# A change to a kernel

A Trainium2 kernel in raw Bass. Each change is traced through the code before it is run; then its result is given, and at the end why.

## The inputs

From the reference program:

~~~python
kernel_name = 'mk_vit_tower_d1_tok_img768_r4_e8acd8'
~~~

The reference program's inputs, by name, type and shape:

~~~text
x: float32 [64, 3, 224, 224]
L0_tok_freq_weight_h: float32 [16]
L0_tok_freq_weight_w: float32 [9]
L0_tok_proj_w: float32 [192, 432]
L0_tok_proj_b: float32 [192]
L0_tok_cls_token: float32 [1, 1, 192]
L0_tok_position_embeddings: float32 [1, 197, 192]
L0_attn_A_re: float32 [192, 64]
L0_attn_A_im: float32 [192, 64]
L0_attn_B_mat: float32 [192, 64]
L0_attn_C_mat: float32 [192, 64]
L0_attn_delta: float32 [192]
L0_ffn_router_w: float32 [192, 8]
L0_ffn_w_gate: float32 [8, 192, 192]
L0_ffn_w_up: float32 [8, 192, 192]
L0_ffn_w_down: float32 [8, 192, 192]
L0_ffn_ws_gate: float32 [192, 768]
L0_ffn_ws_up: float32 [192, 768]
L0_ffn_ws_down: float32 [768, 192]
L0_ffn_sg_w: float32 [192, 1]
L0_ffn_sg_b: float32 [1]
~~~

## The kernel

This version passes the check below. Parts that the changes do not touch are left out, as marked.

~~~python
from contextlib import ExitStack
import numpy as np
import concourse.bass as bass
from concourse import mybir
F32 = mybir.dt.float32
F16 = mybir.dt.float16
U32 = mybir.dt.uint32
ALU = mybir.AluOpType
ACT = mybir.ActivationFunctionType
B, C, IMG, P = 64, 3, 224, 16
SIDE = IMG // P
NPATCH = SIDE * SIDE
# ... lines 13 to 45 left out
NBLK = NTOK // BT + 1
# ... lines 47 to 74 left out
MIN_UNITS = -(-2 * NTOK // UNIT)
STRAIGHT = MIN_UNITS - 2
# ... lines 77 to 79 left out
NLAID = NBLK + 1
# ... lines 81 to 150 left out
def load_toeplitz(queue, pairs, tile, n, landed):
    at, step = n * CG * RW, (2 * RW, CG // 2)
    for first, last, width in BANDS:
        queue.dma_start(tile[first:last, :, :, 0:width].rearrange("p q c t w -> p (q c) (t w)"),
                        bass.AP(pairs.tensor, at + 2 * (SKIP + 1 + first),
                                [(2, last - first), step, (1, 2 * width)])).then_inc(landed, 16)
    queue.dma_start(tile[HALF:HALF + 1].rearrange("p q c t w -> p (q c) (t w)"),
                    bass.AP(pairs.tensor, at + 2 * SKIP, [(RW * D, 1), step, (1, 2 * TC)])).then_inc(landed, 16)
def embed(nc, io, u, area, taps, pairs, resid, mixed, consts, early_in, row_out, yc, spare, weights):
    with ExitStack() as ctx:
# ... lines 161 to 198 left out
        add = sb("add", [HALF, 2, D])
# ... lines 200 to 460 left out
        def _(dve):
# ... lines 462 to 511 left out
            def chain(at):
# ... lines 513 to 546 left out
                if at == 7:
# ... lines 548 to 550 left out
                    dve.sem_inc(s["powers_ready"], 1)
# ... lines 552 to 613 left out
            dve.sem_inc(s["add_ready"], 1)
# ... lines 615 to 683 left out
                load(n)
            for n in range(2):
                load_weights(sp, io, weights, n)
            sp.wait_ge(row_out, 16 * 4)
        @block.tensor
        def _(pe):
            for n in range(NCG):
                if n < HG:
                    tile = early[n % NEARLY]
                    pe.wait_ge(early_in[n % NEARLY], 16 * BAND_DMAS * (n // NEARLY + 1))
                else:
                    tile = t[n % NTAP]
                    pe.wait_ge(t_in[n % NTAP], 16 * BAND_DMAS * ((n - HG) // NTAP + 1))
                for bank, (done, used) in enumerate(((conv0, y0), (conv1, y1))):
                    if n >= 2:
                        pe.wait_ge(used, n - 1)
                    for c in range(2 * bank, 2 * bank + 2):
                        col = (c % 2) * TC
                        for q in range(2):
                            o = ps[q * B:(q + 1) * B, 2 * (n % 2) + bank, col:col + TC]
                            nc.tensor.matmul(o, u[0:HALF + 1, 0, :, channel(n, q, c)], tile[:, q, c // 2, ::-1, c % 2],
                                             start=True, stop=False)
                        for q in range(2):
                            o = ps[q * B:(q + 1) * B, 2 * (n % 2) + bank, col + HALF:col + TC]
                            last = nc.tensor.matmul(o, u[0:HALF, 1, :, channel(n, q, c)],
                                                    tile[0:HALF, q, c // 2, ::-1, c % 2][:, 0:HALF],
                                                    start=False, stop=True)
                    last.then_inc(done, 1)
        def out_view(n, bank):
            at = n % HG * CQ + 2 * bank
            return y[n // HG][:, :, at:at + 2].rearrange("p l c -> p c l")
        def sums(n, bank):
            return ps[:, 2 * (n % 2) + bank, 0:2 * TC].rearrange("p (c l) -> p c l", c=2)
        @block.scalar
        def _(act):
            for n in range(NCG):
                if n == HG:
                    act.wait_ge(y0, HG)
                    act.wait_ge(y1, HG)
                    store_mixed(act, y[0], mixed, 0, block_stored, 0, FIRST_IMAGES)
                act.wait_ge(conv0, n + 1)
                nc.scalar.mul(out_view(n, 0), sums(n, 0), 1.0 / SCALE).then_inc(y0, 1)
            act.wait_ge(y0, NCG)
            act.wait_ge(y1, NCG)
            store_mixed(act, y[1], mixed, 1, block_stored, 0, BLOCK_IMAGES)
            store_mixed(act, y[1], mixed, 1, y_stored, BLOCK_IMAGES, FIRST_IMAGES)
        @block.vector
        def _(dve):
            for tile in t:
                clear_corners(nc, tile)
            for n in range(NCG):
                dve.wait_ge(conv1, n + 1)
                nc.vector.tensor_scalar(out_view(n, 1), sums(n, 1), 1.0 / SCALE, None, ALU.mult).then_inc(y1, 1)
def weight_pieces():
    cuts = [n * W_SHARED // 4 for n in range(4)] + [W_SHARED + e * W_EXPERT for e in range(E + 1)]
    return [(lo, hi - lo) for lo, hi in zip(cuts, cuts[1:])]
def load_weights(queue, io, weights, n):
    at, width = weight_pieces()[n]
    queue.dma_start(weights["stage"][n % 2][:, 0:width], io["w_all"][:, at:at + width]).then_inc(weights["in"][n % 2], 16)
def load_constants(nc, io, ctx):
    def sb(name, shape, dt=F32):
        return ctx.enter_context(nc.sbuf_tensor(name, shape, dt))
    k = {"w_r": sb("wrf", [128, 2, E + 1]),
         "ident": sb("ident", [128, 128], F16),
         "tri": sb("tri", [128, 128], F16),
         "iota": sb("iota", [128, NT, E]),
         "sgb": sb("sgb", [128, NT, E + 1]),
         "ids": sb("ids", [128, (NBLK + 1) * NT], U32),
         "ctab": sb("ctab", [128, table_fields()[1]]),
         "in": ctx.enter_context(nc.semaphore("const_in"))}
    return k
def feed_forward(nc, io, spare, area, block_stored, y_stored, weights, resid, mixed, routed, out, consts):
    with ExitStack() as ctx:
        t = {"w": [ctx.enter_context(nc.sbuf_tensor(f"ffn_w_{n}", [128, W_COLS], F16)) for n in ("hi", "lo")],
             "ident": consts["ident"],
             "units": ctx.enter_context(nc.sbuf_tensor("units", [128, 3, NU], U32)),
             "expert": ctx.enter_context(nc.sbuf_tensor("expert", [128, NU], F32)),
             "pairs": ctx.enter_context(nc.sbuf_tensor("pairs", [128, 1], U32)),
             "xt": [ctx.enter_context(nc.sbuf_tensor(f"xt{i}", [128, 3, BT], F16)) for i in range(XR)],
             "alpha": [ctx.enter_context(nc.sbuf_tensor(f"alpha{i}", [128, NT], F32)) for i in range(XR)],
# ... lines 764 to 770 stand in the diff
    return NT if b < NBLK - 1 else LAST_NT if b == NBLK - 1 else 0
def shared_weights(t):
    w = t["w"]
    wa = [x[:, 0:2 * HS].rearrange("p (k h) -> p k h", k=2) for x in w]
    wb = [x[:, 2 * HS:4 * HS].rearrange("p (k h) -> p k h", k=2) for x in w]
    wd = [x[:, 4 * HS:W_SHARED].rearrange("p (m d) -> p m d", m=NSH) for x in w]
    return wa, wb, wd
def sums_of(t, b, nt):
    n = b * NT
    part = 0 if n < OWN else 1 if n < OWN + SPARE else 2
    at = n - (0, OWN, OWN + SPARE)[part]
    return t["sums"][part][:, at:at + nt]
def shared_expert(nc, io, t, late, spare, area, block_stored, y_stored, weights, resid, mixed, routed, out, consts):
    with ExitStack() as ctx:
        def sb(name, shape, dt=F32):
            return ctx.enter_context(nc.sbuf_tensor(name, shape, dt))
        def sem(name):
            return ctx.enter_context(nc.semaphore(name))
        w, ident = t["w"], t["ident"]
        wa, wb, wd = shared_weights(t)
        xt, alpha = t["xt"], t["alpha"]
        wr = [sb(f"wr_{n}", [128, 2, E + 1], F16) for n in ("hi", "lo")]
        wrf, tri, ids, ctab = (consts[n] for n in ("w_r", "tri", "ids", "ctab"))
        ones = sb("ones", [128, 128], F16)
        fields, _ = table_fields()
        def const(name, shape="p n -> p n", **kw):
            at, n = fields[name]
            return ctab[:, at:at + n].rearrange(shape, **kw)
        valid, far = (const(n, "p (k t) -> p k t", k=2) for n in ("valid", "far"))
        iota, sgb = consts["iota"], consts["sgb"]
        mhalf = sb("mhalf2", [128, NT, 1])
        eps = sb("eps2", [128, NT, 1])
        pieces = weight_pieces()
        stage = weights["stage"]
        staged = weights["in"]
        FIRST_STAGED, STAGES_FROM = 4, 6
        def staged_at(p):
            n = p - STAGES_FROM + FIRST_STAGED
            return n if FIRST_STAGED <= n < len(pieces) else None
        NR = 3
        hin = [sb(f"hin{i}", [128, NT, D]) for i in range(2)]
        yin = [sb(f"yin{i}", [128, NT, D]) for i in range(2)]
        st = sb("st2", [128, NT, 6])
        mv = sb("mv2", [128, NT, 2])
        ve = sb("ve2", [128, NT, 1])
        rs = sb("rs2", [128, NT, 1])
        nm = sb("nm2", [128, NT, 1])
        nb = sb("nb2", [128, NT, 1])
        xn = sb("xn", [128, NT, D])
        rows_w = [sb(f"rows_w{i}", [128, NT, RX // 2], U32) for i in range(NR)]
        xs = [x[:].bitcast(F16)[:, :, 0:XW] for x in rows_w]
        words = [x[:, :, XW // 2:RX // 2] for x in rows_w]
        fill = stage[0][:, 0:NT * RX // 2].bitcast(U32).rearrange("p (t d) -> p t d", t=NT)
        lg = sb("lg", [128, NT, E + 1])
        m8 = sb("m8", [128, NT, 8])
        ix = sb("ix", [128, NT, 8], U32)
        ixf = sb("ixf", [128, NT, 2])
        z = sb("z", [128, NT, 2])
        th = sb("th", [128, NT, 2])
        gb = sb("gb", [128, NT, 2])
        hot = sb("hot", [128, 2, NT, E])
        both = sb("both", [128, NT, E])
        oh = sb("oh", [128, NT + 1, E], F16)
        carry = sb("carry", [128, 1])
        base = sb("base", [128, E])
        rank = sb("rank", [128, NT, E])
        pick = sb("pick", [128, 2, NT, E])
        slotf = sb("slotf", [128, 2, NT])
        slot = [sb(f"slot{i}", [128, 2, NT], U32) for i in range(NR)]
        base_u = sb("base_u", [128, E], U32)
        count = sb("count", [128, E])
        table_at = NT * RX // 2
        over = stage[0][:, table_at:table_at + E * NBLK].rearrange("p (e b) -> p e b", e=E)
        units = sb("units_of", [128, E])
        table_at += E * NBLK
        starts = stage[0][:, table_at:table_at + (E + 1) * E].rearrange("p (a e) -> p a e", e=E)
        start = sb("start", [128, E + 1])
        jump = sb("jump", [128, E + 1])
        ge, gj = (stage[1][:, i * NU * (E + 1):(i + 1) * NU * (E + 1)].rearrange("p (u e) -> p u e", u=NU)
                  for i in range(2))
# ... lines 851 to 864 left out
        names = ("spare_out", "area_out", "oh_ready", "rank_ps", "ranks_read", "slots_ready", "last_block",
                 "sent0", "sent1", "sent2", "carried", "table", "fill_clear", "fill_ready", "base_ready", "fillers", "stage_hi", "stage_lo", "wrf_hi", "wr_ready", "memsets",
                 "rows_in0", "rows_in1", "h2_ready", "stats_ready", "mv_ready", "nm_ready", "ve_ready", "rs_ready", "nb_ready", "xn_ready",
                 "xhi_ready", "xlo_ready", "xt_ps", "xt_0", "xt_a", "lg_ps", "lg_ready", "route", "th_ready",
                 "g_ps", "u_ps", "sg_ready", "hf_ready",
                 "hh_ready", "hl_ready", "down", "out_ready")
# ... lines 871 to 882 left out
        def turn(p):
# ... lines 884 to 888 left out
        def _(sp):
# ... lines 890 to 907 left out
            def lay(b):
                if b < NOW:
                    sp.wait_ge(s["out_ready"], 2 * (b + 1))
# ... lines 911 to 913 left out
                if b < NBLK - 1:
                    sp.dma_start(rows(out, b, NT), sums).then_inc(late["laid"], 16)
                else:
                    at = (NBLK - 1) * BT
                    mid = LAST_START + 128
                    sp.dma_start(out[at:mid], sums[at - LAST_START:128, 0]).then_inc(late["laid"], 16)
                    sp.dma_start(out[mid:NTOK].rearrange("(t p) d -> p t d", p=128),
                                 sums[:, 1:]).then_inc(late["laid"], 16)
# ... lines 922 to 955 left out
        def _(pe):
# ... lines 957 to 985 left out
            def up(c):
                b, m = divmod(c, NSH)
                if c >= 2:
                    pe.wait_ge(s["hf_ready"], c - 1)
                for k, (ps, done) in enumerate(((psg, "g_ps"), (psu, "u_ps"))):
# ... lines 991 to 996 left out
            def down(c):
                b, m = divmod(c, NSH)
                pe.wait_ge(s["hl_ready"], c + 1)
                for t in range(NT):
                    if m == 0 and t % 2 == 0 and b:
                        pe.wait_ge(s["out_ready"], 2 * (b - 1) + t // 2 + 1)
# ... lines 1003 to 1009 left out
                last.then_inc(s["down"], 1)
# ... lines 1011 to 1016 left out
            def body(p, at, n):
                for i in range(n):
                    c = at + i
                    up(c)
                    if i == turn(p):
# ... lines 1022 to 1024 left out
                    if c >= 2:
                        down(c - 2)
# ... lines 1027 to 1031 left out
            for c in (NSH * NOW - 2, NSH * NOW - 1):
                down(c)
        @block.scalar
        def _(act):
# ... lines 1036 to 1065 left out
            def silu(c):
                act.wait_ge(s["g_ps"], c + 1)
                if c >= 2:
                    act.wait_ge(s["hf_ready"], c - 1)
                nc.scalar.activation(sg[c % 2][:], psg[:, c % 2], ACT.Silu, scale=1.0 / SCALE).then_inc(s["sg_ready"], 1)
            def high(c):
                act.wait_ge(s["hf_ready"], c + 1)
                if c >= 2:
                    act.wait_ge(s["down"], c - 1)
                nc.scalar.copy(hh[c % 2][:], hf[c % 2][:]).then_inc(s["hh_ready"], 1)
# ... lines 1076 to 1104 left out
        def _(pool):
# ... lines 1106 to 1126 left out
            def send(b, t):
                q = b % NR
                if t == 0:
# ... lines 1130 to 1132 left out
                    nc.gpsimd.tensor_tensor(carry[:], eps[:, 0], eps[:, 0], ALU.add).then_inc(s["carried"], 1)
# ... lines 1134 to 1161 left out
        def _(dve):
# ... lines 1163 to 1252 left out
            def unit_table():
                k = [1]
                def step(ins):
                    k[0] += 1
                    ins.then_inc(s["table"], 1)
                    dve.wait_ge(s["table"], k[0])
                X = mybir.AxisListType.X
                nc.vector.tensor_copy(base_u[:], base[:]).then_inc(s["base_ready"], 1)
                step(nc.vector.tensor_tensor(count[:], base[:], const("cap"), ALU.subtract))
                step(nc.vector.tensor_tensor(over, count[:].unsqueeze(2).to_broadcast([128, E, NBLK]),
                                             const("thr").unsqueeze(1).to_broadcast([128, E, NBLK]), ALU.is_gt))
                step(nc.vector.tensor_reduce(units[:], over, op=ALU.add, axis=X))
                step(nc.vector.tensor_tensor(starts, units[:].unsqueeze(1).to_broadcast([128, E + 1, E]),
                                             const("below", "p (a e) -> p a e", e=E), ALU.mult))
                step(nc.vector.tensor_reduce(start[:], starts, op=ALU.add, axis=X))
                nc.vector.tensor_copy(jump[:, 0:1], const("starts")[:, 0:1])
                step(nc.vector.scalar_tensor_tensor(out=jump[:, 1:E + 1], in0=units[:], scalar=-float(UNIT),
                                                    in1=const("starts")[:, 1:E + 1], op0=ALU.mult, op1=ALU.add))
                shape = [128, NU, E + 1]
                step(nc.vector.tensor_tensor(ge[:], const("unit").unsqueeze(2).to_broadcast(shape),
# ... lines 1273 to 1280 left out
                nc.vector.scalar_tensor_tensor(out=rowf[:], in0=const("unit"), scalar=float(UNIT), in1=rowf[:],
# ... lines 1282 to 1286 left out
                step(nc.vector.tensor_tensor(pairs2[:], start[:, E:E + 1].to_broadcast([128, NU // 2]),
                                             const("even"), ALU.is_gt))
# ... lines 1289 to 1291 left out
            def hidden(c):
                i = c % 2
                dve.wait_ge(s["sg_ready"], c + 1)
                dve.wait_ge(s["u_ps"], c + 1)
                if c >= 2:
                    dve.wait_ge(s["hl_ready"], c - 1)
                nc.vector.scalar_tensor_tensor(out=hf[i][:], in0=psu[:, i], scalar=1.0 / SCALE, in1=sg[i][:],
                                               op0=ALU.mult, op1=ALU.mult).then_inc(s["hf_ready"], 1)
            def low(c):
                dve.wait_ge(s["hh_ready"], c + 1)
                nc.vector.tensor_tensor(hl[c % 2][:], hf[c % 2][:], hh[c % 2][:],
                                        ALU.subtract).then_inc(s["hl_ready"], 1)
            def token_out(b):
                dve.wait_ge(s["down"], NSH * (b + 1))
                for i in range(NT):
# ... lines 1307 to 1310 left out
                    if i % 2:
                        last.then_inc(s["out_ready"], 1)
            nc.vector.tensor_copy(base[:], const("cap")).then_inc(s["table"], 1)
            dve.wait_ge(s["table"], 1)
# ... lines 1315 to 1327 left out
            def body(p, at, n):
                r = p + 1
                for i in range(n):
                    c = at + i
                    hidden(c)
                    if i == turn(p):
# ... lines 1334 to 1342 left out
                    if i == turn(p):
# ... lines 1344 to 1357 left out
def routed_experts(nc, t, late, weights, routed, out):
    with ExitStack() as ctx:
        def sb(name, shape, dt=F32):
            return ctx.enter_context(nc.sbuf_tensor("unit_" + name, shape, dt))
        w, ident = t["w"], t["ident"]
        H1 = HE - 128
        XB = 4
        BEHIND = 5
        xt = [sb(f"xtu{i}", [128, 3, UNIT], F16) for i in range(XB)]
        token = [sb(f"token{i}", [128, NT], U32) for i in range(2)]
        words = sb("words", [128, NU * NT, 4], U32)
        gates = [sb(f"gates{i}", [128, NT]) for i in range(2)]
        gate1 = sb("gate_part", [128, NT])
        sg0, sg1 = (weights["stage"][0][:, i * UNIT:(i + 1) * UNIT] for i in range(2))
        h0 = [sb(f"h0_{i}", [128, UNIT]) for i in range(2)]
        h1 = [sb(f"h1_{i}", [128, UNIT]) for i in range(2)]
        h0h = [sb(f"h0h{i}", [128, UNIT], F16) for i in range(2)]
        h0l = [sb(f"h0l{i}", [128, UNIT], F16) for i in range(2)]
        h1s = [sb(f"h1s{i}", [128, UNIT], F16) for i in range(2)]
        const = sb("const", [128, 1])
        carry = sb("carry", [128, 1])
        y = [sb(f"yu{i}", [128, NT, D]) for i in range(2)]
        psg = ctx.enter_context(nc.psum_tensor("u_gate", [128, 512], F32))
        psu = ctx.enter_context(nc.psum_tensor("u_up", [128, 512], F32))
        psc = ctx.enter_context(nc.psum_tensor("u_short", [128, 512], F32))
        pso = ctx.enter_context(nc.psum_tensor("u_out", [128, 2, 512], F32))
        gps = ctx.enter_context(nc.psum_tensor("guest_up", [128, 2, 512], F32))
        gpo = ctx.enter_context(nc.psum_tensor("guest_out", [128, 512], F32))
        wa, wb, wd = shared_weights(t)
        sgx = [weights["stage"][1][:, i * HB:(i + 1) * HB] for i in range(2)]
        hfx = [weights["stage"][1][:, (2 + i) * HB:(3 + i) * HB] for i in range(2)]
        hhx = [sb(f"guest_hh{i}", [128, HB], F16) for i in range(2)]
        hlx = [sb(f"guest_hl{i}", [128, HB], F16) for i in range(2)]
        names = ("x_in0", "x_in1", "x_in2", "x_in3", "w_in0", "w_in1", "w_in2", "w_in3", "parts_ready", "meta", "g_ps", "u_ps", "c_ps", "sg0_ready",
                 "sg1_ready", "h0_ready", "h1_ready", "h0h_ready", "h0l_ready", "h1h_ready", "h1l_ready", "down",
                 "y_a", "y_d", "sent0", "sent1", "turn", "begun", "const_ready")
        s = {name: ctx.enter_context(nc.semaphore("r_" + name)) for name in names}
        block = ctx.enter_context(nc.Block())
        def pairs(eng):
            return eng.value_load(t["pairs"][0:1, 0:1], min_val=MIN_UNITS // 2 - 1,
                                  max_val=(MAX_UNITS + 1) // 2 - 1) + 1
        def schedule(n, eng, body):
            for i in range(STRAIGHT):
                body(i, i % 2, i % XB, 16 * (i // XB + 1))
            with eng.Fori(0, n - STRAIGHT // 2) as j:
                for i in range(2):
                    body(2 * j + (STRAIGHT + i), i, i, 16 * j + 16 * (STRAIGHT // XB + 1))
        def table(eng, row, i):
            lo, hi = ((0, XROWS - UNIT), (W_SHARED, W_SHARED + (E - 1) * W_EXPERT), (1, NU + 1))[row]
            return eng.value_load(t["units"][0:1, row, bass.ds(i, 1)], min_val=lo, max_val=hi)
        def guest(i):
            return GUEST_OF.get(i) if isinstance(i, int) else None
        def guest_place(j):
            half, m = divmod(j, NSH)
            b, side = NOW + half // 2, half % 2
            return b, side, m, min(NT // 2, tiles(b) - side * NT // 2)
        def wait(eng, name, value):
            if not (isinstance(value, int) and value <= 0):
                eng.wait_ge(s[name], value)
        @block.sync
        def _(sp):
            n = pairs(nc.sync)
            def load(i, q, k, landed):
                wait(sp, "h1_ready", i - (XB if isinstance(i, int) else 2) + 1)
                at = table(nc.sync, 0, i)
                sp.dma_start_transpose(xt[k][:], routed[bass.ds(at, UNIT), 0:XW // 2].bitcast(F16)
                                       ).then_inc(s[f"x_in{k}"], 16)
                sp.dma_start(words[:, bass.ds(i * NT, NT)],
                             routed[bass.ds(at, UNIT), XW // 2:RX // 2].rearrange("(t p) d -> p t d", p=128)
                             ).then_inc(s[f"w_in{k}"], 16)
            def land(q, value):
                sp.wait_ge(s[f"sent{q}"], value)
                sp.sem_inc(late["landed"], 1)
            def sent_by(i):
                return 32 * (i - i % 2) + 64
            sp.sem_inc(late["landed"], 1)
            for i in range(STRAIGHT):
                load(i, i % 2, i % XB, 16 * (i // XB + 1))
                if i >= BEHIND:
                    land((i - BEHIND) % 2, sent_by(i - BEHIND))
            land((STRAIGHT - BEHIND) % 2, sent_by(STRAIGHT - BEHIND))
# ... lines 1439 to 1445 stand in the diff
                land(i, 64 * more)
            for i in range(2):
                land(i, 64 * n)
        @block.tensor
        def _(pe):
            n = pairs(nc.tensor)
            pe.wait_ge(s["begun"], 1)
            def up(i, k, landed):
                col = table(nc.tensor, 1, i)
                pe.wait_ge(s[f"x_in{k}"], landed)
                x = xt[k]
                wait(pe, "h0_ready", i)
                wait(pe, "h1_ready", i)
                pe.wait_ge(s["begun"], 1)
                for k, (ps, done) in enumerate(((psg, "g_ps"), (psu, "u_ps"), (psc, "c_ps"))):
                    a, b = k * 128, 2 * HE + k * 128
                    prods = ((0, a, 0), (1, a, 0), (0, a, 2), (0, b, 1), (1, b, 1))
                    for m, (part, off, c) in enumerate(prods):
                        last = nc.tensor.matmul(ps[:], w[part][:, bass.ds(col + off, 128)], x[:, c],
                                                start=(m == 0), stop=(m == 4))
                    last.then_inc(s[done], 1)
            def down(i, q):
                col = table(nc.tensor, 1, i)
                wait(pe, "y_d", i)
                wait(pe, "y_a", i)
                pe.wait_ge(s["h0l_ready"], i + 1)
                pe.wait_ge(s["h1l_ready"], i + 1)
                pe.wait_ge(s["begun"], 1)
                prods = ((h0h, 0, 4 * HE), (h0h, 1, 4 * HE), (h0l, 0, 4 * HE), (h1s, 0, 4 * HE + D),
                         (h1s, 1, 4 * HE + D))
                for k in range(NT):
                    o = pso[:, k // 2, (k % 2) * D:(k % 2 + 1) * D]
                    for m, (h, part, off) in enumerate(prods):
                        last = nc.tensor.matmul(o, h[q][:, k * 128:(k + 1) * 128],
                                                w[part][:, bass.ds(col + off, D)],
                                                start=(m == 0 and k % 2 == 0), stop=(m == 4), skip_group_check=True)
                last.then_inc(s["down"], 1)
            def guest_up(j):
                b, side, m, nt = guest_place(j)
                cols, ts = slice(m * 128, (m + 1) * 128), slice(side * HB, side * HB + nt * 128)
                if j >= 2:
                    pe.wait_ge(late["hf_ready"], j - 1)
                for k in range(2):
                    prods = ((wa[0], 0), (wa[1], 0), (wa[0], 2), (wb[0], 1), (wb[1], 1))
                    for a, (wt, x) in enumerate(prods):
                        last = nc.tensor.matmul(gps[:, j % 2, k * HB:k * HB + nt * 128], wt[:, k, cols],
                                                t["xt"][b % XR][:, x, ts], start=(a == 0), stop=(a == 4))
                last.then_inc(late["g_ps"], 1)
            def guest_down(j):
                b, side, m, nt = guest_place(j)
                pe.wait_ge(late["hl_ready"], j + 1)
                if m == 0 and j:
                    pe.wait_ge(late["out_ready"], j // NSH)
                for k in range(nt):
                    for a, (hx, r) in enumerate(((hhx, 0), (hhx, 1), (hlx, 0))):
                        last = nc.tensor.matmul(gpo[:, k * D:(k + 1) * D], hx[j % 2][:, k * 128:(k + 1) * 128],
                                                wd[r][:, m], start=(a == 0 and m == 0 and k == 0),
                                                stop=(a == 2 and m == NSH - 1), skip_group_check=True)
                last.then_inc(late["down_ps"], 1)
            def body(i, q, k, landed):
                up(i, k, landed)
                if guest(i) is not None:
                    guest_up(guest(i))
                if not (isinstance(i, int) and i == 0):
                    down(i - 1, 1 - q)
                if isinstance(i, int) and guest(i - 1) is not None:
                    guest_down(guest(i - 1))
            schedule(n, pe, body)
            guest_down(GUESTS - 1)
            down(2 * n - 1, 1)
        @block.scalar
        def _(act):
            n = pairs(nc.scalar)
            S = slice(128 - H1, 128)
            def y_out(i, q):
                act.wait_ge(s["down"], i + 1)
                wait(act, f"sent{q}", 32 * (i - q))
                act.wait_ge(s["meta"], i + 1)
# ... lines 1524 to 1529 stand in the diff
                nc.scalar.activation(sg0[:], psg[:], ACT.Silu, scale=1.0 / SCALE).then_inc(s["sg0_ready"], 1)
                act.wait_ge(s["c_ps"], i + 1)
                wait(act, "h1_ready", i)
                nc.scalar.activation(sg1[S], psc[0:H1], ACT.Silu, scale=1.0 / SCALE).then_inc(s["sg1_ready"], 1)
                act.wait_ge(s["h0_ready"], i + 1)
                wait(act, "down", i - 1)
                nc.scalar.copy(h0h[q][:], h0[q][:]).then_inc(s["h0h_ready"], 1)
                act.wait_ge(s["h1_ready"], i + 1)
                nc.scalar.copy(h1s[q][S], h1[q][S]).then_inc(s["h1h_ready"], 1)
                j = guest(i)
                if j is not None:
                    act.wait_ge(late["g_ps"], j + 1)
                    if j >= 2:
                        act.wait_ge(late["hf_ready"], j - 1)
                    nj = guest_place(j)[3] * 128
                    nc.scalar.activation(sgx[j % 2][:, 0:nj], gps[:, j % 2, 0:nj], ACT.Silu,
                                         scale=1.0 / SCALE).then_inc(late["sg_ready"], 1)
                if not (isinstance(i, int) and i == 0):
                    y_out(i - 1, 1 - q)
                if j is not None:
                    act.wait_ge(late["hf_ready"], j + 1)
# ... lines 1551 to 1558 stand in the diff
            def send(i, q):
# ... lines 1560 to 1581 stand in the diff
            schedule(n, pool, body)
            send(2 * n - 1, 1)
            pool.wait_ge(late["landed"], 2 * n + 1)
            pool.wait_ge(late["out_ready"], HALVES)
            wait(pool, "turn", 2 * n)
            nc.gpsimd.tensor_tensor(carry[:], const[:], const[:], ALU.add).then_inc(s["turn"], 1)
            for b in range(NOW, NBLK):
                sums, at = sums_of(t, b, tiles(b)), b * BT
                if b == NBLK - 1:
                    mid = LAST_START + 128
                    nc.gpsimd.dma_start(out[at:mid], sums[at - LAST_START:128, 0],
                                        accum_op=ALU.add).then_inc(late["added"], 16)
                    sums, at = sums[:, 1:], mid
                end = min(NTOK, (b + 1) * BT)
                nc.gpsimd.dma_start(out[at:end].rearrange("(t p) d -> p t d", p=128), sums,
                                    accum_op=ALU.add).then_inc(late["added"], 16)
            pool.wait_ge(late["added"], 16 * (HOSTED + 1))
        @block.vector
        def _(dve):
            n = pairs(nc.vector)
            S = slice(128 - H1, 128)
            def meta(i, q):
                word = words[:, bass.ds(i * NT, NT)]
                first = word[:, :, 1:2].bitcast(F32)
                expert = t["expert"][:, bass.ds(i, 1)]
                nc.vector.scalar_tensor_tensor(out=gate1[:].unsqueeze(2), in0=first, scalar=expert,
                                               in1=word[:, :, 2:3].bitcast(F32), op0=ALU.is_equal,
                                               op1=ALU.mult).then_inc(s["parts_ready"], 1)
                dve.wait_ge(s["parts_ready"], i + 1)
                wait(dve, f"sent{q}", 32 * (i - q))
                wait(dve, "y_a", i - 1)
                nc.vector.tensor_copy(token[q][:].unsqueeze(2), word[:, :, 0:1])
                nc.vector.tensor_tensor(gates[q][:].unsqueeze(2), gate1[:].unsqueeze(2), word[:, :, 3:4].bitcast(F32),
                                        ALU.add).then_inc(s["meta"], 1)
            def y_out(i, q):
                dve.wait_ge(s["down"], i + 1)
                wait(dve, f"sent{q}", 32 * (i - q))
                dve.wait_ge(s["meta"], i + 1)
                for k in range(2):
                    last = nc.vector.tensor_scalar(y[q][:, k], pso[:, 0, k * D:(k + 1) * D], gates[q][:, k:k + 1], None,
                                                   ALU.mult)
                last.then_inc(s["y_d"], 1)
            def guest_out(j):
                b, side, m, nt = guest_place(j)
                if m < NSH - 1:
                    return
                dve.wait_ge(late["down_ps"], j + 1)
                dve.wait_ge(late["laid"], 16 * NLAID)
                for k in range(nt):
                    at = 2 * side + k
                    last = nc.vector.tensor_scalar(sums_of(t, b, NT)[:, at], gpo[:, k * D:(k + 1) * D],
                                                   t["alpha"][b % XR][:, at:at + 1], None, ALU.mult)
                last.then_inc(late["out_ready"], 1)
            dve.sem_inc(s["begun"], 1)
            dve.wait_ge(s["const_ready"], 1)
            def body(i, q, k, landed):
                dve.wait_ge(s[f"w_in{k}"], landed)
                dve.wait_ge(s["sg0_ready"], i + 1)
                dve.wait_ge(s["u_ps"], i + 1)
                nc.vector.scalar_tensor_tensor(out=h0[q][:], in0=psu[:], scalar=1.0 / SCALE, in1=sg0[:], op0=ALU.mult,
                                               op1=ALU.mult).then_inc(s["h0_ready"], 1)
                dve.wait_ge(s["sg1_ready"], i + 1)
                nc.vector.scalar_tensor_tensor(out=h1[q][S], in0=psc[S], scalar=1.0 / SCALE, in1=sg1[S],
                                               op0=ALU.mult, op1=ALU.mult).then_inc(s["h1_ready"], 1)
                dve.wait_ge(s["h0h_ready"], i + 1)
                nc.vector.tensor_tensor(h0l[q][:], h0[q][:], h0h[q][:], ALU.subtract).then_inc(s["h0l_ready"], 1)
                dve.wait_ge(s["h1h_ready"], i + 1)
                nc.vector.tensor_tensor(h1s[q][0:H1], h1[q][S], h1s[q][S], ALU.subtract).then_inc(s["h1l_ready"], 1)
                if isinstance(i, int) and guest(i - 2) is not None:
                    guest_out(guest(i - 2))
                j = guest(i)
                if j is not None:
                    dve.wait_ge(late["sg_ready"], j + 1)
                    dve.wait_ge(late["g_ps"], j + 1)
                    if j >= 2:
                        dve.wait_ge(late["hl_ready"], j - 1)
                    nj = guest_place(j)[3] * 128
                    nc.vector.scalar_tensor_tensor(out=hfx[j % 2][:, 0:nj], in0=gps[:, j % 2, HB:HB + nj],
                                                   scalar=1.0 / SCALE, in1=sgx[j % 2][:, 0:nj], op0=ALU.mult,
                                                   op1=ALU.mult).then_inc(late["hf_ready"], 1)
                if not (isinstance(i, int) and i == 0):
                    meta(i - 1, 1 - q)
                    y_out(i - 1, 1 - q)
                if j is not None:
                    dve.wait_ge(late["hh_ready"], j + 1)
                    nc.vector.tensor_tensor(hlx[j % 2][:, 0:nj], hfx[j % 2][:, 0:nj], hhx[j % 2][:, 0:nj],
                                            ALU.subtract).then_inc(late["hl_ready"], 1)
# ... lines 1669 to 1783 left out
~~~

## The check

Each version is built for the chip and then run in the instruction-level simulator with its race detector on. The run must end, and the outputs must be finite and agree with the reference within bounds. A version can fail by a data race, a semaphore race, a deadlock, NaN or inf, wrong values, a read of memory that it has not written, or a refusal by the build. The simulator fills memory that was never written with NaN and refuses most reads of bytes that still belong to an earlier tile.

## Change 1, to the kernel above

~~~diff
--- before.py
+++ after.py
@@ -764,7 +764,7 @@
              "sums": [ctx.enter_context(nc.sbuf_tensor("sums", [128, OWN, D], F32))[:]]
              + [x[:, 0:HELD * D].rearrange("p (t d) -> p t d", d=D) for x in (spare, area)]}
         late = {name: ctx.enter_context(nc.semaphore("e_" + name)) for name in
-                ("g_ps", "sg_ready", "hf_ready", "hh_ready", "hl_ready", "down_ps", "out_ready", "laid", "landed", "added")}
+                ("g_ps", "sg_ready", "hf_ready", "hh_ready", "hl_ready", "down_ps", "out_ready", "laid", "landed", "added", "allowed")}
         shared_expert(nc, io, t, late, spare, area, block_stored, y_stored, weights, resid, mixed, routed, out, consts)
         routed_experts(nc, t, late, weights, routed, out)
 def tiles(b):
@@ -1439,7 +1439,6 @@
             with nc.sync.Fori(0, n - STRAIGHT // 2) as j:
                 for i in range(2):
                     load(2 * j + (STRAIGHT + i), i, i, None)
-                for i in range(2):
                     land(i, 64 * j + sent_by(STRAIGHT - 4))
             more = nc.sync.value_load(t["pairs"][0:1, 0:1], min_val=MIN_UNITS // 2 - 1, max_val=(MAX_UNITS + 1) // 2 - 1)
             for i in range(2):
@@ -1524,6 +1523,9 @@
                 for k in range(2, NT):
                     last = nc.scalar.mul(y[q][:, k], pso[:, 1, (k - 2) * D:(k - 1) * D], gates[q][:, k:k + 1])
                 last.then_inc(s["y_a"], 1)
+            def allow(i):
+                act.wait_ge(late["landed"], table(nc.scalar, 2, i))
+                act.sem_inc(late["allowed"], 1)
             def body(i, q, k, landed):
                 act.wait_ge(s["g_ps"], i + 1)
                 wait(act, "h0_ready", i)
@@ -1551,8 +1553,11 @@
                     if j >= 2:
                         act.wait_ge(late["down_ps"], j - 1)
                     nc.scalar.copy(hhx[j % 2][:, 0:nj], hfx[j % 2][:, 0:nj]).then_inc(late["hh_ready"], 1)
+                if not (isinstance(i, int) and i == 0):
+                    allow(i - 1)
             schedule(n, act, body)
             y_out(2 * n - 1, 1)
+            allow(2 * n - 1)
         @block.gpsimd
         def _(pool):
             n = pairs(nc.gpsimd)
@@ -1560,22 +1565,19 @@
                 pool.wait_ge(s["meta"], i + 1)
                 pool.wait_ge(s["y_a"], i + 1)
                 pool.wait_ge(s["y_d"], i + 1)
-                if isinstance(i, int) and i == 0:
-                    pool.wait_ge(late["laid"], 16 * NLAID)
-                pool.wait_ge(late["landed"], table(nc.gpsimd, 2, i))
-                wait(pool, "turn", i)
-                nc.gpsimd.tensor_tensor(carry[:], const[:], const[:], ALU.add).then_inc(s["turn"], 1)
+                pool.wait_ge(late["allowed"], i + 1)
+                if not isinstance(i, int):
+                    wait(pool, "turn", i)
+                    nc.gpsimd.tensor_tensor(carry[:], const[:], const[:], ALU.add).then_inc(s["turn"], 1)
                 for k in range(NT):
-                    if k == 0 and isinstance(i, int):
-                        pool.wait_ge(s["c_ps"], i + 3)
-                    if k == 2 and isinstance(i, int):
-                        pool.wait_ge(s["down"], i + 2)
                     nc.gpsimd.indirect_dma_start(
                         out=out[:, :], out_offset=bass.IndirectOffsetOnAxis(ap=token[q][:, k:k + 1], axis=0),
                         in_=y[q][:, k, :], in_offset=None, bounds_check=NTOK - 1,
                         oob_is_err=False, compute_op=ALU.add).then_inc(s[f"sent{q}"], 16)
             nc.gpsimd.memset(const[:], 0.0).then_inc(s["const_ready"], 1)
             pool.wait_ge(s["const_ready"], 1)
+            pool.wait_ge(late["laid"], 16 * NLAID)
+            pool.sem_inc(s["turn"], STRAIGHT - 1)
             def body(i, q, k, landed):
                 if not (isinstance(i, int) and i == 0):
                     send(i - 1, 1 - q)
~~~

### Trace

1. The diff, in order.
- `late` gains a semaphore, `allowed`. No buffer, bank or shape changes.
- Sync block: in the `Fori`, `land` moves into the same inner loop as `load`. Touches `landed`, `sent0/1`, `h1_ready`.
- ACT block: new `allow(i)` reads row 2 of `units`, waits on `landed`, increments `allowed`. It is called at the end of `body` for `i - 1`, and once for `2n - 1`.
- Pool `send`: the wait on `landed` becomes `allowed >= i + 1`. The `turn` step stays only for non-integer `i`. The waits on `c_ps` and `down` are removed.
- Pool prologue: `laid` is waited once, and `turn` gets `sem_inc(STRAIGHT - 1)`.

2. The `turn` count. Pool's `schedule` calls `body` with integers 0..S-1 (S = `STRAIGHT`), and each sends `i - 1`, so integer sends are 0..S-2, S-1 of them. The first loop trip sends unit `2*0 + S - 1`, a non-integer, and waits `turn >= S-1`, which the `sem_inc` supplies. That send raises it to S. A middle trip for unit u finds u. `send(2 * n - 1, 1)` leaves 2n, and the tail's `wait(pool, "turn", 2 * n)` is met exactly. Every increment comes from Pool, and each `carry` write still waits for the write before it. Closed.

3. The `allowed` count. ACT calls `allow(i-1)` in bodies 1..2n-1, then `allow(2n-1)`. After `allow(u)` the count is u+1, and Pool waits `allowed >= i + 1`. Only ACT increments it, so one increment meets each value. Closed.

4. Is row 2 legal and written for ACT? `table(nc.scalar, 2, i)` uses `value_load` on `t["units"]`. ACT already does a `value_load` of `t["pairs"]`, and PE reads the same `units` tile with a register index `i - 1` in `down`. Pool read row 2 of this tensor in the same block before the change. The writer belongs to the earlier `shared_expert` stage. Its lines are left out, but no write to `units` is printed in this block. The wait value is a register, as it was on Pool. Closed on the printed lines.

5. Does the new route still order conflicting adds? The chain for unit u is: the DMAs of earlier units raise `sent{q}`; SP waits and does `sem_inc(landed)`; ACT waits `landed >= table` and does `sem_inc(allowed)`; Pool waits `allowed` and then issues `indirect_dma_start`. The wait and increment on ACT are both sequencer operations in program order, and `sem_inc` does not have to vouch for engine work here. `y_a`, `y_d` and `meta` stay as engine-attached waits. The order is preserved.

6. Can a `sent` wait be filled by later DMAs? The Trainium skill's DMA page warns that DMAs in flight on one semaphore can fill a count early. `sent0` serves units v-4 and v-2. `y_out(v-2)` on both engines waits `32 * (i - q)`, which is everything through v-4 on that parity, before `y_a` and `y_d` let Pool send v-2. Within a unit four DMAs add 64, and the wait asks for the full 64. Closed.

7. ACT now blocks where Pool blocked before. Is there a cycle in the straight part? The printed range lets row 2 be as much as NU+1; the strictest use for unit u is landed = u+1, meaning units 0..u-1. ACT stands at the end of body(u+1). SP lands u-1 after `load(u+4)`, which waits `h1_ready >= u+1`, i.e. h1 of unit u. ACT's body(u+1) has already passed its h1 waits. `land(u-1)` needs send(u-1), which needs `allowed >= u`, already given. Example u=10: SP in iteration 14 waits `h1_ready >= 11`, then `sent1` for unit 9. No cycle.

8. The loop part. `load(v)` waits `h1_ready >= v-1`. In the new order `land` of v-4 follows `load(v)` directly. For unit u, v = u+3, and the load waits `h1_ready >= u+2`, h1 of unit u+1. ACT in body(u+1) has issued `sg1` and waited on `h1_ready >= i+1` (unit u+1) before its `h1s` copy, so it is already met. With the old order, the even landing would have followed `load(u+4)`, asking for h1 of u+2, whose `sg1` ACT would not reach. The hunk in SP removes that cycle for both parities.

9. The seam and the end. The straight loop lands through S-6, the single `land` adds S-5, and trip j=0 does load(S), land S-4, load(S+1), land S-3. For u = S-3, load(S) wants `h1_ready >= S-1`, h1 of S-2, and ACT is in body(S-2): met. The last trip loads 2n-2 and 2n-1 and lands 2n-6 and 2n-5. `64 * more`, with more = n-1, lands 2n-4 and 2n-3; `64 * n` lands 2n-2 and then 2n-1. `allow(2n-1)` needs at most unit 2n-2, whose landing needs no further load. `y_out(2n-1)` before it needs unit 2n-3 sent, allowed in body(2n-2). Pool's last `landed >= 2n+1` counts the initial 1 plus 2n. Closed.

10. Do DVE or PE wait on something behind `allow`? DVE in body(u+1) needs `hh_ready` for a guest, and that copy is issued before `allow`. Its `meta(u)` needs unit u-2 sent, already allowed. Thus `meta`, `y_a` and `y_d` for u all arrive while ACT waits. PE's `h0_ready`, `h1_ready`, `y_a` and `y_d` waits for this unit are likewise ahead of the block. Closed.

11. The removed Pool waits. `c_ps >= i+3` and `down >= i+2` concern PSUM results of later units; in SBUF the DMA reads only `y[q]` and `token[q]`, written before `y_a`, `y_d` and `meta`. `y[q]` and `token[q]` are rewritten only after `sent{q}`. The waits guarded no bytes that the send touches. The removed `turn` op touches only `carry` and `const`; its effect on the DMA is not visible in the printed lines, and the old integer path already had a `c_ps` wait between it and the first DMA.

12. `laid` is now waited before body(0). Its increments come from DMAs issued by the previous stage's SP (`lay`), so no wait in this block feeds them. It still precedes every accumulate into `out`; SP's initial `landed` increment and ACT may run earlier but touch nothing of `out`. `allow(0)` needs `landed >= 1`, which SP supplies first. Closed.

13. Weighing. The riskiest change is ACT blocking on `landed`, a possible deadlock; it closes because `land` of v-4 now follows `load(v)` at once, so the needed `h1_ready` is one ACT has already passed. The residual doubt is the unseen content of row 2 and the role of the dropped `turn` operation. No fault is found, so the forecast is a pass.

Verdict before the run: it passes the check (chance of passing: 80 in 100).

### Result

The version passed the check.

## Why change 1 passed

A near version deadlocked:

~~~text
DeadlockException: Deadlock detected!
simulate(): machine quiescent with 5 timeline(s) still parked — deadlock:
  Core 0: DVE waits for ACT, ACT waits for SP, SP waits for DVE.
  The program has branches, so an instruction said to be still to come may never run.
  Core 0: DVE is stuck at I-24387 (EventSemaphore, just before kernel.py:1644): r_sg0_ready (Sem236) is 49 and must be >= 50. ACT I-22031 (Activation, kernel.py:1533) adds 1 on each pass of its loop, and ACT is stuck in that loop at I-22067; 1 more instruction would add to it.
[cut]
~~~

From that version to this one:

~~~diff
--- before.py
+++ after.py
@@ -1440,5 +1440,4 @@
                 for i in range(2):
                     load(2 * j + (STRAIGHT + i), i, i, None)
-                for i in range(2):
                     land(i, 64 * j + sent_by(STRAIGHT - 4))
             more = nc.sync.value_load(t["pairs"][0:1, 0:1], min_val=MIN_UNITS // 2 - 1, max_val=(MAX_UNITS + 1) // 2 - 1)
~~~

The easiest break is the new wait on ACT, `act.wait_ge(late["landed"], table(nc.scalar, 2, i))`, because ACT also produces what DVE needs and SP's loads wait on DVE. Inside the `Fori`, `load(v)` waits `h1_ready >= v - 1`. The printed order now puts `land(i, 64 * j + sent_by(STRAIGHT - 4))` directly after each load.

The near version issued both loads before either landing. Its message has `r_sg0_ready` at 49. ACT has therefore issued units 0 to 48 and most likely stands in `allow(47)`. DVE, in body 49, has finished h1 for 49 units. SP is most likely at `load(51)`, which needs `h1_ready >= 50`. Unit 46 lands only after that load, so `landed` stays at 47 (the initial 1 plus units 0 to 45). ACT needs 48 if unit 47 must follow unit 46. DVE waits for ACT, ACT for SP and SP for DVE, as the message says; the exact SP and ACT waits are inferred.

In the passing order, `load(50)` needs only `h1_ready >= 49`, unit 46 lands next, and ACT proceeds. The rule comes from the code: no landing that ACT waits for may sit behind a load that needs later ACT work.

The trace in hindsight. The forecast was right. Step 8 decided it: it found the h1 of unit u+2 that the old order would have demanded, which fits u = 47 and the 49 in the message.

Step 8 is false in one phrase, "removes that cycle for both parities". In the old order the odd landing v-3 followed `load(v+1)`, which is `load(u+3)` and needs only `h1_ready >= u+2`, already met. Only the even landing closed a cycle.

Steps 4 and 7 rest on left-out lines: who writes row 2 of `units`, and what values it holds. Step 11 left the purpose of the dropped `turn` operation open. The pass shows only that none of these does harm on the simulator's inputs; it does not tell what the left-out lines hold or what the dropped operation was for, and it says nothing of the chip.

To carry over. When a wait for DMA completions moves onto an engine that also feeds the pipeline, work out for each unit which load precedes the landing it needs, and check that the load's own wait is met by work that engine has already issued. Do this for both halves of a loop unrolled by two.
